# A change to a kernel

A Trainium2 kernel in raw Bass. Each change is traced through the code before it is run; then its result is given, and at the end why.

## The inputs

From the reference program:

~~~python
kernel_name = 'mk_adaln_ffn_d1_seqx_r4_f74301'
_drawn_inputs = setup_inputs
def setup_inputs(seed: int=0):
    np.random.seed(seed)
    _w = jnp.asarray
    def _rec_inputs():
        import jax
        import jax.numpy as jnp
        _rk = jax.random.key(seed)
        x = -1.394e-06 + 0.9999 * jax.random.normal(jax.random.fold_in(_rk, 1), (16, 256, 512), jnp.float32)
        _lenS = 256 - jax.random.randint(jax.random.fold_in(_rk, 7), (16,), 0, max(1, 256 // 4) + 1, jnp.int32)
        _lenS2 = 256 - jax.random.randint(jax.random.fold_in(_rk, 8), (16,), 0, max(1, 256 // 4) + 1, jnp.int32)
        cond_2048 = -0.00499425 + 1.0058 * jax.random.normal(jax.random.fold_in(_rk, 11), (16, 512), jnp.float32)
        return (x, cond_2048)
    x, cond_2048 = _rec_inputs()
    def _L0_cond_setup():
        import jax, jax.numpy as jnp
        import numpy as np
        B, T, D = (16, 128, 512)
        key = jax.random.key(seed)
        k0, k1, k2, k3 = jax.random.split(key, 4)
        scale = 1.0 / np.sqrt(D)
        return {'initial_state': jax.random.normal(k0, (B, D), jnp.float32), 'inputs': jax.random.normal(k1, (B, T, D), jnp.float32), 'W_ih': jax.random.normal(k2, (D, 3 * D), jnp.float32) * scale, 'W_hh': jax.random.normal(k3, (D, 3 * D), jnp.float32) * scale, 'b_ih': jnp.zeros((3 * D,), jnp.float32), 'b_hh': jnp.zeros((3 * D,), jnp.float32)}
    _L0_cond_all = _L0_cond_setup()
    _L0_cond_in = {k: v for k, v in _L0_cond_all.items() if k in ('W_ih', 'W_hh', 'b_ih', 'b_hh')}
    del _L0_cond_all
    def _L0_ffn_setup():
        import jax, jax.numpy as jnp
        import numpy as np
        IN_F, OUT_F = (512, 512)
        N_EXPERTS, RANK, TOP_K = (8, 128, 2)
        key = jax.random.key(seed)
        k_x, k_r, k_a, k_b = jax.random.split(key, 4)
        hidden_states = jax.random.normal(k_x, (4, 1024, IN_F), dtype=jnp.float32)
        router_w = jax.random.normal(k_r, (IN_F, N_EXPERTS), dtype=jnp.float32) * IN_F ** (-0.5)
        Wa = jax.random.normal(k_a, (N_EXPERTS, IN_F, RANK), dtype=jnp.float32) * IN_F ** (-0.5)
        Wb = jax.random.normal(k_b, (N_EXPERTS, RANK, OUT_F), dtype=jnp.float32) * RANK ** (-0.5)
        return {'hidden_states': hidden_states, 'router_w': router_w, 'Wa': Wa, 'Wb': Wb}
    _L0_ffn_all = _L0_ffn_setup()
    _L0_ffn_in = {k: v for k, v in _L0_ffn_all.items() if k in ('router_w', 'Wa', 'Wb')}
    del _L0_ffn_all
    return {'x': x, 'cond_2048': cond_2048, 'L0_cond_W_ih': _L0_cond_in['W_ih'], 'L0_cond_W_hh': _L0_cond_in['W_hh'], 'L0_cond_b_ih': _L0_cond_in['b_ih'], 'L0_cond_b_hh': _L0_cond_in['b_hh'], 'L0_ffn_router_w': _L0_ffn_in['router_w'], 'L0_ffn_Wa': _L0_ffn_in['Wa'], 'L0_ffn_Wb': _L0_ffn_in['Wb']}
def setup_inputs(seed=0):
    import zlib
    import numpy as np
    out = dict(_drawn_inputs(seed))
    spreads = {'L0_cond_b_ih': (0.0, 0.1), 'L0_cond_b_hh': (0.0, 0.1)}
    factors = {}
    for name, (base, spread) in spreads.items():
        noise = np.random.default_rng([zlib.crc32(name.encode()), seed]).standard_normal(out[name].shape)
        drawn = base * np.exp(spread * noise) if base else spread * noise
        out[name] = jnp.asarray(drawn.astype(out[name].dtype))
    for name, factor in factors.items():
        out[name] = (out[name] * factor).astype(out[name].dtype)
    return out
~~~

## The kernel

This version passes the check below. Parts that the changes do not touch are left out, as marked.

~~~python
from contextlib import ExitStack
import concourse.bass as bass
from concourse import mybir
F32 = mybir.dt.float32
F16 = mybir.dt.float16
U32 = mybir.dt.uint32
ALU = mybir.AluOpType
ACT = mybir.ActivationFunctionType
P = 128
PART_SCALE = 128.0
# ... lines 11 to 17 stand in the diff
        eng.wait_ge(sem, value)
def gru_moe_kernel(nc, x, cond, W_ih, W_hh, b_ih, b_hh, router_w, Wa, Wb, out):
    B, T, D = x.shape
    NE, _, R = Wa.shape
# ... lines 22 to 36 stand in the diff
    def after(step, us):
        while us > 0:
            us -= STEP_US if step < T else ITEM_US
            step += 1
# ... lines 41 to 67 stand in the diff
        def sb(name, shape, dt=F32):
            return ctx.enter_context(nc.sbuf_tensor(name, shape, dt))
        def ps(name, shape):
            return ctx.enter_context(nc.psum_tensor(name, shape, F32))
        def sem(name):
            return ctx.enter_context(nc.semaphore(name))
        whh32 = sb("whh32", [P, K, 3, K, P])
        wih32 = sb("wih32", [P, K, 3, D])
        ih_place = wih32[:, :, :, :].rearrange("p k g n -> p (k g n)")
# ... lines 77 to 81 left out
        whh = sb("whh", [P, 2, K, K, 3 * P], F16)
        wx = sb("wx", [P, 2, K, K, 2 * P], F16)
        win = sb("win", [P, 2, K, K, P], F16)
        W_WORDS = 2 * (K * R + D)
        wab = sb("wab", [P, NE, W_WORDS], F16)
        wa = wab[:, :, 0:2 * K * R].rearrange("p e (w k r) -> p e w k r", w=2, k=K)
        wb = wab[:, :, 2 * K * R:W_WORDS].rearrange("p e (w n) -> p e w n", w=2)
# ... lines 89 to 97 left out
        step_rows = sb("step_rows", [P, 2])
# ... lines 99 to 107 left out
        XIN, XS = 3, 3
        cond_sb = sb("cond_sb", [P, P])
        cond_t = sb("cond_t", [P, K, 32])
        xin = sb("xin", [P, XIN, D])
        x128 = sb("x128", [P, D])
        xh = sb("xh", [P, 2, 2, D], F16)
        xs = sb("xs", [P, XS, 2, K, P], F16)
        gi_n = sb("gi_n", [P, 2, K, P])
        HB = 3
        st = sb("st", [P, K, 32], F16)
        hparts = sb("hparts", [P, HB, K, S, 32], F16)
        hist = sb("hist", [P, HB, K, S, B])
        tr = sb("tr", [P, 3 * K, 32])
# ... lines 121 to 129 left out
        hf = sb("hf", [P, 2, K, P], F16)
# ... lines 131 to 163 left out
        slots = sb("slots", [P, NB, 2], U32)
        ended = sb("ended", [P, MOST, NE])
        ended4 = sb("ended4", [P, MOST, 4])
        ended2 = sb("ended2", [P, MOST, 2])
# ... lines 168 to 186 stand in the diff
        STATE_TILES = [max(N_TILES[i::2]) for i in range(2)]
        state_rows = [nc.dram_tensor(f"state_rows{i}", [STATE_TILES[i] * P, 2 * D], F16, kind="Internal").ap()
                      for i in range(2)]
        out_rows = [nc.dram_tensor(f"out_rows{c}", [nt * P, D], F32, kind="Internal").ap()
# ... lines 191 to 206 stand in the diff
            return obank if m < LAST else last_o[(m - LAST) % len(last_o)]
# ... lines 208 to 220 left out
        weights_split = sem("weights_split")
# ... lines 222 to 228 left out
        xlo_ready = sem("xlo_ready")
        x_turned = [sem(f"x{i}_turned") for i in range(2)]
# ... lines 231 to 239 stand in the diff
        z_summed = sem("z_summed")
# ... lines 241 to 248 left out
        both_parts_ready = sem("both_parts_ready")
# ... lines 250 to 257 left out
        rank_read = sem("rank_read")
        hft_turned = [sem(f"hft{i}_turned") for i in range(2)]
# ... lines 260 to 263 left out
        wts_ready = sem("wts_ready")
        plan_const = sem("plan_const")
        plan_step = sem("plan_step")
        cleared = [sem(f"cleared{i}") for i in range(2)]
        scattered = [sem(f"scattered{i}") for i in range(2)]
        table_stored = sem("table_stored")
        tile_w_loaded = [sem(f"tile_w{i}_loaded") for i in range(RING)]
        tile_x_loaded = [sem(f"tile_x{i}_loaded") for i in range(RING)]
        y_done = sem("y_done")
        yhi_ready = sem("yhi_ready")
        ylo_ready = sem("ylo_ready")
        o_done = sem("o_done")
        rbuf_ready = sem("rbuf_ready")
        rbuf_stored = [sem(f"rbuf{i}_stored") for i in range(2)]
        got_loaded = [sem(f"got{i}_loaded") for i in range(2)]
        left_loaded = [sem(f"left{i}_loaded") for i in range(2)]
        sum_step = sem("sum_step")
        comb_step = sem("comb_step")
        acc_done = sem("acc_done")
        out_sent = [sem(f"out{i}_sent") for i in range(2)]
        N_CONST = 18
        TOP_STEPS, RN_STEPS, PLAN_STEPS = 2, 2, 24
        SPLITS = []
# ... lines 287 to 322 left out
        def splits_before(n):
            return sum(len(SPLITS[i][4]) for i in range(n))
# ... lines 325 to 335 left out
        def _(sp):
# ... lines 337 to 363 left out
            def clear(i, t):
                sp.dma_start(state_rows[i][t * P:(t + 1) * P, :], nothing[:, :]).then_inc(cleared[i], 16)
            def load_tile(t):
                c = chunk_of_tile(t)
                row = (t - FIRST_TILE[c]) * P
                if t == FIRST_TILE[c]:
# ... lines 370 to 392 stand in the diff
                    sp.dma_start(whh32[32 * j:32 * j + 32, k, :, :, :].rearrange("p g j c -> p (g j c)"),
# ... lines 394 to 426 left out
            for n in range(STEPS):
# ... lines 428 to 436 left out
                if b < NB and s == 0 and b > FIRST:
                    load_x(b)
                if s == S - 1 and b < NB:
# ... lines 440 to 454 stand in the diff
        def _(pool):
            nc.gpsimd.memset(cond_sb[:, :], 0.0).then_inc(consts_ready, 1)
            nc.gpsimd.memset(bias_h[:, :, :], 0.0)
            nc.gpsimd.memset(bias_i[:, :, :], 0.0)
            nc.gpsimd.memset(bias_n[:, :], 0.0).then_inc(consts_ready, 1)
            nc.gpsimd.memset(st[:, :, :], 0.0).then_inc(consts_ready, 1)
# ... lines 461 to 506 left out
            def choose(f):
# ... lines 508 to 512 left out
                wait(pool, chosen_ready, 2 * f)
                nc.gpsimd.tensor_copy(top_no[:, :], top_at[:, :]).then_inc(gap_ready, 1)
                pool.wait_ge(gap_ready, 3 * (f + 1))
# ... lines 516 to 522 stand in the diff
                                            ).then_inc(both_ready, 1)
                    pool.wait_ge(both_ready, f + 1)
                    if f in FIRST_BLOCK:
                        nc.gpsimd.tensor_copy(so_far[:, f, :], both[:, :]).then_inc(so_far_ready, 1)
                    else:
                        pool.wait_ge(so_far_ready, f)
                        nc.gpsimd.tensor_tensor(so_far[:, f, :], so_far[:, f - 1, :], both[:, :], ALU.add
                                                ).then_inc(so_far_ready, 1)
# ... lines 531 to 536 stand in the diff
                r0, most = f * RN_STEPS, NORM_FLOOR * PROD_SCALE
                pool.wait_ge(ssum_ready, f + 1)
                nc.gpsimd.tensor_scalar(normf[:, :], ssum[:, :], PROD_SCALE, most * most, ALU.mult, ALU.max
                                        ).then_inc(rnorm_step, 1)
                pool.wait_ge(rnorm_step, r0 + 1)
                wait(pool, wt_ready, f)
                nc.gpsimd.tensor_tensor(rnorm[:, :], normf[:, :], root_pow[:, :], ALU.pow).then_inc(rnorm_step, 1)
# ... lines 544 to 557 stand in the diff
                counts = rank[:, b1 - 1, NE:2 * NE]
                def sum_eight(to, by_two, by_four, of, step):
                    pool.wait_ge(plan_step, step)
                    nc.gpsimd.tensor_tensor(by_four, of[:, :, 0:4], of[:, :, 4:8], ALU.add).then_inc(plan_step, 1)
                    pool.wait_ge(plan_step, step + 1)
# ... lines 563 to 601 left out
                sum_eight(owner[:, 0:nt], ended2[:, 0:nt, :], ended4[:, 0:nt, :], ended[:, 0:nt, :], step + 19)
                pool.wait_ge(plan_step, step + 22)
                nc.gpsimd.tensor_scalar(owner_row[:, 0:nt], owner[:, 0:nt], float(NE - 1), float(P), ALU.min, ALU.mult
                                        ).then_inc(plan_step, 1)
# ... lines 606 to 628 stand in the diff
            def gather(f):
                wait(pool, sum_step, 2 * (f - 1))
                t1 = FIRST_TILE[chunk_of[f] + 1]
# ... lines 632 to 639 left out
            for n in range(STEPS):
                if n % S == X_AT + 1 and n // S + FIRST < NB:
# ... lines 642 to 662 stand in the diff
                act.dma_start(wih32[:, k, :, :].rearrange("p g n -> p (g n)"), W_ih[k * P:(k + 1) * P, :]
                              ).then_inc(wih_loaded[k], 16)
            def split_win(k):
# ... lines 666 to 669 left out
                nc.scalar.activation(x128[:, :], wih32[:, k, 2, :], ACT.Copy, scale=PART_SCALE).then_inc(win_scaled, 1)
            def split_weights(n):
                loaded, count, src, hi, _ = SPLITS[n]
                act.wait_ge(loaded, count)
# ... lines 674 to 680 stand in the diff
                wait(act, x_turned[b % 2], 32 * ((b - FIRST) // 2))
                nc.scalar.activation(xh[:, b % 2, 0, :], xin[:, b % XIN, :], ACT.Copy, scale=PART_SCALE
                                     ).then_inc(xhi_ready, 1)
            def scale_x(b):
                wait(act, xlo_ready, b)
                act.wait_ge(win_split, K)
                nc.scalar.activation(x128[:, :], xin[:, b % XIN, :], ACT.Copy, scale=PART_SCALE).then_inc(x_scaled, 1)
# ... lines 688 to 696 stand in the diff
                                     bias=bias_n_scaled[:, m:m + 1]).then_inc(gi_ready, 1)
# ... lines 698 to 701 left out
            def gru_step(n):
                act.wait_ge(rh_summed, n + 1)
                nc.scalar.activation(rr[:, :], pre[:, RG, :, :].rearrange("p k b -> p (k b)"), ACT.Sigmoid,
                                     scale=1 / PROD_SCALE).then_inc(r_ready, 1)
                act.wait_ge(z_summed, n + 1)
                zpre = pre[:, ZG, :, :].rearrange("p k b -> p (k b)")
                nc.scalar.activation(zz[:, :, :].rearrange("p k b -> p (k b)"), zpre, ACT.Sigmoid,
                                     scale=1 / PROD_SCALE).then_inc(z_ready, 1)
                nc.scalar.activation(omz[:, :], zpre, ACT.Sigmoid, scale=-1 / PROD_SCALE)
# ... lines 711 to 716 stand in the diff
                    act.wait_ge(logits_done, f)
                    act.wait_ge(hft_turned[(f - 1) % 2], 16 * ((f - 1) // 2 + 1))
                nc.scalar.activation(hf[:, part, :, :].rearrange("p k (s b) -> p (k s) b", b=B),
# ... lines 720 to 725 left out
            def weigh(f):
# ... lines 727 to 729 left out
                nc.scalar.activation(wt[:, :], gap[:, :], ACT.Sigmoid, scale=rnorm[:, :]).then_inc(wt_ready, 1)
            def split_y(m):
                act.wait_ge(y_done, m + 1)
                wait(act, o_done, m - 1)
# ... lines 734 to 744 stand in the diff
                    split_y(item_at[n])
                if n + 2 < T:
                    seed(n + 2)
# ... lines 748 to 759 stand in the diff
# ... lines 760 to 781 left out
# ... lines 782 to 789 stand in the diff
                copy_high(n)
                beside(n)
            for n in range(T, STEPS):
                beside(n)
        @block.vector
        def _(dve):
# ... lines 796 to 802 stand in the diff
                for src, hi, lo in SPLITS[n][4]:
                    nc.vector.scalar_tensor_tensor(out=lo, in0=src, scalar=PART_SCALE, in1=hi, op0=ALU.mult,
                                                   op1=ALU.subtract).then_inc(weights_split, 1)
# ... lines 806 to 830 left out
            def prepare_state():
# ... lines 832 to 834 left out
# ... lines 835 to 853 stand in the diff
                                        ALU.add).then_inc(z_summed, 1)
                dve.wait_ge(r_ready, n + 1)
                nc.vector.tensor_tensor(rhn[:, :, :].rearrange("p k b -> p (k b)"), rr[:, :],
                                        pre[:, HN, :, :].rearrange("p k b -> p (k b)"), ALU.mult).then_inc(rhn_ready, 1)
# ... lines 858 to 888 left out
            def sum_rows(f):
# ... lines 890 to 892 left out
                dve.wait_ge(wts_ready, f + 1)
                wait(dve, sum_step, 2 * f)
                nc.vector.scalar_tensor_tensor(out=acc[:, :], in0=got[2 * i], scalar=wts[:, f, 0:1], in1=left[i][:, :],
                                               op0=ALU.mult, op1=ALU.add).then_inc(sum_step, 1)
# ... lines 897 to 911 stand in the diff
                if n in item_at:
                    split_y(item_at[n])
                if n in route_at[5]:
# ... lines 915 to 922 stand in the diff
# ... lines 923 to 938 left out
        def _(pe):
            def turned(b, k, part):
# ... lines 941 to 950 stand in the diff
                if b < FIRST:
                    pe.wait_ge(xlo_ready, b + 1)
                else:
                    pe.wait_ge(x_turned[b % 2], 32 * ((b - FIRST) // 2 + 1))
            def pair_part(p, half):
# ... lines 956 to 961 stand in the diff
                                         bias_row[rows, :, :].rearrange("p g c -> p (g c)"), start=True, stop=False,
                                         skip_group_check=True, tile_position=(32 * j, 32 * j))
                    wait_turned(b)
                for k in (2 * half, 2 * half + 1):
                    for ph, pw in TERMS:
                        for j in range(K):
                            mm = nc.tensor.matmul(bank[32 * j:32 * j + 32, P:3 * P], turned(b, k, ph)[:, t0:t0 + 2 * B],
                                                  wx[:, pw, k, j, :], start=False, stop=(k == K - 1),
                                                  skip_group_check=True)
                if half:
                    mm.then_inc(pair_done, 1)
            def n_part(b, m, half):
                for i in range(6 * half, 6 * half + 6):
                    k, (ph, pw) = i // len(TERMS), TERMS[i % len(TERMS)]
                    if i == 0:
                        wait_turned(b)
                        wait(pe, gi_ready, K * b + m if b else m - 1)
# ... lines 979 to 985 stand in the diff
                    mm.then_inc(gi_done, 1)
            def state_part(n):
                g = gates[n % 2]
                prior = hparts[:, past(n - 1), :, (n - 1) % S, :]
                pe.wait_ge(seeded, n + 1)
# ... lines 991 to 1004 stand in the diff
                pe.wait_ge(hf_ready, 2 * (f + 1))
                wait(pe, top_step, f * TOP_STEPS)
# ... lines 1007 to 1013 stand in the diff
                        mm = nc.tensor.matmul(nbank[:, P:P + NE], hf[:, ph, k, :], rw[:, pw, k, :],
                                              start=(n == 0 and f >= NB - 2), stop=(n == 3 * K - 1),
                                              skip_group_check=True)
                        n += 1
                mm.then_inc(logits_done, 1)
            def count_ranks(f):
# ... lines 1020 to 1025 left out
                if not first:
                    pe.wait_ge(so_far_ready, f)
                    mm = nc.tensor.matmul(nbank[:, n0:n0 + NE], all_ones[:, :], so_far[:, f - 1, :], start=False,
                                          stop=True, skip_group_check=True)
                if last:
                    pe.wait_ge(so_far_ready, f + 1)
                    mm = nc.tensor.matmul(nbank[:, n0 + NE:n0 + 2 * NE], all_ones[:, :], so_far[:, f, :], start=False,
                                          stop=True, skip_group_check=True)
# ... lines 1034 to 1050 stand in the diff
            def expert_up(m):
                pe.wait_ge(ylo_ready, m + 1)
# ... lines 1053 to 1066 stand in the diff
                i, s = n // S, n % S
                if n in item_at:
                    expert_down(item_at[n])
                if i + 1 < NB:
                    n_part(i + 1, s // 2, s % 2)
# ... lines 1072 to 1091 stand in the diff
            pe.wait_ge(win_split, K)
            for m in range(K):
                n_part(0, m, 0)
# ... lines 1095 to 1103 stand in the diff
                beside(n)
            for n in range(T, STEPS):
# ... lines 1106 to 1108 left out
def kernel(**inputs):
# ... lines 1110 to 1114 left out
    for name in _INS:
        a = np.ascontiguousarray(inputs[name])
        arrays[f"in_{name}"] = a
        args.append(nc.dram_tensor(f"in_{name}", a.shape, mybir.dt.from_np(a.dtype), kind="ExternalInput").ap())
    shape = inputs['x'].shape
    args.append(nc.dram_tensor("out_0", shape, F32, kind="ExternalOutput").ap())
    gru_moe_kernel(nc, *args)
    return run_bass_kernel_spmd(nc, [arrays], core_ids=[0]).results[0]["out_0"]
~~~

## The check

Each version is built for the chip and then run in the instruction-level simulator with its race detector on. The run must end, and the outputs must be finite and agree with the reference within bounds. A version can fail by a data race, a semaphore race, a deadlock, NaN or inf, wrong values, a read of memory that it has not written, or a refusal by the build. The simulator fills memory that was never written with NaN and refuses most reads of bytes that still belong to an earlier tile.

## Change 1, to the kernel above

~~~diff
--- before.py
+++ after.py
@@ -11,7 +11,8 @@
 PROD_SCALE = PART_SCALE * PART_SCALE
 TERMS = ((0, 0), (0, 1), (1, 0))
 NORM_FLOOR = 1e-12
-CHUNKS = (7, 6, 4, 4, 4, 4, 2)
+CHUNKS = (6, 5, 5, 5, 4, 4)
+DENSE = 3
 HN, RG, ZG = 0, 1, 2
 def wait(eng, sem, value):
     if value > 0:
@@ -22,15 +23,15 @@
     K = D // P
     S = P // B
     NB = T // S
-    AHEAD = 4
+    AHEAD = 3
     FIRST = 3
     assert B * 2 == 32 and R == P and D == K * P and K == 4 and NE == S == 8
-    assert sum(CHUNKS) == NB - 1
+    assert sum(CHUNKS) == NB - DENSE
     N_TILES = [2 * nb + NE - 1 for nb in CHUNKS]
     FIRST_TILE = [sum(N_TILES[:c]) for c in range(len(CHUNKS) + 1)]
     FIRST_BLOCK = [sum(CHUNKS[:c]) for c in range(len(CHUNKS) + 1)]
     TILES, MOST = FIRST_TILE[-1], max(N_TILES)
-    ITEMS = TILES + NE
+    ITEMS = TILES + DENSE * NE
     chunk_of = [c for c, nb in enumerate(CHUNKS) for _ in range(nb)]
     def at(f, s):
         return (f + 1) * S + s if f < NB - 1 else T + 2 * s
@@ -41,27 +42,38 @@
         return step
     STEP_US, ITEM_US = 3.7, 1.3
     PLAN_AT = [at(FIRST_BLOCK[c + 1] - 1, 4) for c in range(len(CHUNKS))]
-    item_step, gather_step = [], {}
+    item_step, tile_of, dense_of, gather_step = [], {}, {}, {}
     step = read = 0
     for c, nb in enumerate(CHUNKS):
-        step = max(step, after(PLAN_AT[c], 8 + 2.4 * nb + 8))
-        step += step % 2 if step < T else 0
-        for _ in range(N_TILES[c]):
+        step = max(step, after(PLAN_AT[c], 10 + STEP_US * nb + 10))
+        for t in range(FIRST_TILE[c], FIRST_TILE[c + 1]):
+            step += step % 2 if step < T else 0
+            tile_of[len(item_step)] = t
             item_step.append(step)
             step += 2 if step < T else 1
+            while step >= T and len(dense_of) < min(DENSE * NE, 2 * sum(item_step[m] >= T for m in tile_of)):
+                dense_of[len(item_step)] = len(dense_of)
+                item_step.append(step)
+                step += 1
         read = max(read, after(item_step[-1] + 2, 4))
         for f in range(FIRST_BLOCK[c], FIRST_BLOCK[c + 1]):
             gather_step[f] = read
             read = after(read, 5)
-    for _ in range(NE):
+    while len(dense_of) < DENSE * NE:
+        dense_of[len(item_step)] = len(dense_of)
         item_step.append(step)
         step += 1
     STEPS = max(step, max(gather_step.values())) + 8
     item_at = {n: m for m, n in enumerate(item_step)}
+    tile_at = {item_step[m]: t for m, t in tile_of.items()}
+    dense_at = {item_step[m]: d for m, d in dense_of.items()}
+    item_of_tile = {t: m for m, t in tile_of.items()}
+    item_of_dense = {d: m for m, d in dense_of.items()}
     gather_at = {n: f for f, n in gather_step.items()}
     plan_at = {n: c for c, n in enumerate(PLAN_AT)}
+    scatter_at = {after(PLAN_AT[c], 10) + i: FIRST_BLOCK[c] + i for c, nb in enumerate(CHUNKS) for i in range(nb)}
     route_at = [{at(f, s): f for f in range(NB)} for s in range(S)]
-    assert len(item_at) == ITEMS and len(gather_at) == NB - 1
+    assert len(item_at) == ITEMS and len(gather_at) == NB - DENSE and len(tile_of) == TILES
     x_blocks = x.rearrange("b (n t) d -> n t b d", t=S)
     out_blocks = out.rearrange("b (n t) d -> n t b d", t=S)
     with ExitStack() as ctx:
@@ -168,19 +180,19 @@
         owner = sb("owner", [P, MOST])
         owner_row = sb("owner_row", [P, MOST])
         w_rows = sb("w_rows", [P, TILES], U32)
-        HFT, RING = 8, 3
+        HFT, RING = 8, 4
         def carve(place, n0, count, words, dt):
             cut = [place[:, n0 + i * words:n0 + (i + 1) * words] for i in range(count)]
             return [c.bitcast(F16) for c in cut] if dt == F16 else cut
         hft = carve(hh_place, 2 * NE * R, HFT, D, F16)
         tile_w = carve(ih_place, 0, RING, W_WORDS // 2, F16)
         tile_x = carve(ih_place, RING * W_WORDS // 2, RING, D, F16)
-        rbuf = carve(ih_place, RING * (W_WORDS // 2 + D), 2, D, F32)
+        rbuf = [sb(f"rbuf{i}", [P, D]) for i in range(2)]
         got = carve(hh_place, 0, 4, D, F32)
         nothing = sb("nothing", [P, 2 * D], F16)
         left = [sb(f"left{i}", [P, D]) for i in range(2)]
         pick_w = sb("pick_w", [P, 2, NE])
-        comb = sb("comb", [P, NE])
+        comb = sb("comb", [P, DENSE, NE])
         y = sb("y", [P, 2, 2, P], F16)
         acc = sb("acc", [P, D])
         last_acc = sb("last_acc", [P, D])
@@ -191,16 +203,15 @@
                     for c, nt in enumerate(N_TILES)]
         w_table = nc.dram_tensor("w_table", [NE * P, W_WORDS], F16, kind="Internal").ap()
         gates = [ps(f"gates{i}", [P, 4 * P]) for i in range(2)]
+        zbank = ps("zbank", [P, 4 * P])
         pairs = [ps(f"pairs{i}", [P, 4 * P]) for i in range(2)]
         nbank = ps("nbank", [P, 4 * P])
         ybank = ps("ybank", [P, 4 * P])
         obank = ps("obank", [P, 4 * P])
-        rbank = ps("rbank", [P, 4 * P])
-        first_banks = [obank, ybank, rbank]
-        last_y, last_o = [ybank, rbank], [obank] + pairs + [gates[1]]
+        last_y, last_o = [ybank, zbank], [obank] + pairs + [gates[1]]
         LAST = min(m for m in range(ITEMS) if item_step[m] >= T - 1)
         def n_at(b, m):
-            return rbank if b == 0 and m % 2 else nbank
+            return ybank if b == 0 and m % 2 else nbank
         def y_at(m):
             return ybank if m < LAST else last_y[(m - LAST) % 2]
         def o_at(m):
@@ -231,9 +242,11 @@
         pair_done = sem("pair_done")
         primed = sem("primed")
         seeded = sem("seeded")
+        z_seeded = sem("z_seeded")
         gi_done = sem("gi_done")
         gi_ready = sem("gi_ready")
-        gates_done = sem("gates_done")
+        rh_done = sem("rh_done")
+        z_done = sem("z_done")
         rh_turned = sem("rh_turned")
         rh_summed = sem("rh_summed")
         z_turned = sem("z_turned")
@@ -370,23 +383,25 @@
                     wait_scattered(sp, c)
                 if t < RING:
                     sp.wait_ge(weights_split, splits_before(len(SPLITS)))
-                wait(sp, y_done, t - RING + 1)
+                if t >= RING:
+                    sp.wait_ge(y_done, item_of_tile[t - RING] + 1)
                 sp.dma_start_transpose(tile_x[t % RING].rearrange("p (g t) -> p g t", g=2 * K),
                                        state_rows[c % 2][row:row + P, :]).then_inc(tile_x_loaded[t % RING], 16)
             def store_tile(t):
                 c = chunk_of_tile(t)
                 row = (t - FIRST_TILE[c]) * P
                 sp.wait_ge(rbuf_ready, t + 1)
-                sp.dma_start(out_rows[c][row:row + P, :], rbuf[t % 2]).then_inc(rbuf_stored[t % 2], 16)
+                sp.dma_start(out_rows[c][row:row + P, :], rbuf[t % 2][:, :]).then_inc(rbuf_stored[t % 2], 16)
             def load_left(f):
                 wait(sp, out_sent[f % 2], 16 * (f // 2))
                 sp.dma_start(left[f % 2][:, :], x_blocks[f]).then_inc(left_loaded[f % 2], 16)
             def store(f):
                 sp.wait_ge(sum_step, 2 * (f + 1))
                 sp.dma_start(out_blocks[f], left[f % 2][:, :]).then_inc(out_sent[f % 2], 16)
-            def store_last():
-                sp.wait_ge(acc_done, NE)
-                sp.dma_start(out_blocks[NB - 1], xin[:, (NB - 1) % XIN, :]).then_inc(out_sent[(NB - 1) % 2], 16)
+            def store_dense(i):
+                f = NB - DENSE + i
+                sp.wait_ge(acc_done, NE * (i + 1))
+                sp.dma_start(out_blocks[f], xin[:, f % XIN, :]).then_inc(out_sent[f % 2], 16)
             def load_hh(k):
                 for j in range(K):
                     d0 = j * P + k * 32
@@ -440,15 +455,16 @@
                     turn_x(b)
                 if n in route_at[2]:
                     turn_states(route_at[2][n])
-                if item_at.get(n + 4, ITEMS) < TILES:
-                    load_tile(item_at[n + 4])
-                if item_at.get(n - 2, ITEMS) < TILES:
-                    store_tile(item_at[n - 2])
+                if n + 6 in tile_at:
+                    load_tile(tile_at[n + 6])
+                if n - 2 in tile_at:
+                    store_tile(tile_at[n - 2])
+                if dense_at.get(n - 2, 0) % NE == NE - 1:
+                    store_dense(dense_at[n - 2] // NE)
                 if n - SUM in gather_at:
                     store(gather_at[n - SUM])
                 if n in gather_at:
                     load_left(gather_at[n])
-            store_last()
             for i in range(2):
                 sp.wait_ge(out_sent[i], 16 * (NB // 2))
         @block.gpsimd
@@ -516,7 +532,7 @@
                 for t in range(2):
                     nc.gpsimd.tensor_scalar(chosen[:, f, t, :], expert_no[:, :], top_no[:, t:t + 1], None, ALU.is_equal
                                             ).then_inc(chosen_ready, 1)
-                if f < NB - 1:
+                if f < NB - DENSE:
                     pool.wait_ge(chosen_ready, 2 * (f + 1))
                     wait(pool, rank_done, f)
                     nc.gpsimd.tensor_tensor(both[:, :], chosen[:, f, 0, :], chosen[:, f, 1, :], ALU.add
@@ -531,6 +547,8 @@
             def add_parts(f):
                 pool.wait_ge(hft_turned[f % 2], 16 * (f // 2 + 1))
                 wait(pool, ssum_ready, f)
+                if f < NB - 1:
+                    pool.wait_ge(both_parts_ready, 2 * (at(f, 4) + 2))
                 nc.gpsimd.tensor_tensor(hsum[:, :], hft[f % HFT][:, 0:D], hft[f % HFT][:, D:2 * D], ALU.add
                                         ).then_inc(hsum_ready, 1)
             def invert_norm(f):
@@ -544,14 +562,15 @@
             def scale_weights(f):
                 pool.wait_ge(wt_ready, f + 1)
                 nc.gpsimd.tensor_scalar(wts[:, f, :], wt[:, :], 1 / PROD_SCALE, None, ALU.mult).then_inc(wts_ready, 1)
-            def combine():
-                f = NB - 1
-                pool.wait_ge(wts_ready, NB)
+            def combine(i):
+                f = NB - DENSE + i
+                pool.wait_ge(wts_ready, f + 1)
+                wait(pool, comb_step, 3 * i)
                 for t in range(2):
                     nc.gpsimd.tensor_scalar(pick_w[:, t, :], chosen[:, f, t, :], wts[:, f, t:t + 1], None, ALU.mult
                                             ).then_inc(comb_step, 1)
-                pool.wait_ge(comb_step, 2)
-                nc.gpsimd.tensor_tensor(comb[:, :], pick_w[:, 0, :], pick_w[:, 1, :], ALU.add).then_inc(comb_step, 1)
+                pool.wait_ge(comb_step, 3 * i + 2)
+                nc.gpsimd.tensor_tensor(comb[:, i, :], pick_w[:, 0, :], pick_w[:, 1, :], ALU.add).then_inc(comb_step, 1)
             def plan(c):
                 b0, b1, nb, nt = FIRST_BLOCK[c], FIRST_BLOCK[c + 1], CHUNKS[c], N_TILES[c]
                 step = PLAN_STEPS * c
@@ -606,23 +625,25 @@
                 pool.wait_ge(plan_step, step + 23)
                 nc.gpsimd.tensor_scalar(w_rows[:, FIRST_TILE[c]:FIRST_TILE[c + 1]], owner_row[:, 0:nt], own_row[:, :],
                                         None, ALU.add).then_inc(plan_step, 1)
-            def scatter(c):
-                pool.wait_ge(plan_step, PLAN_STEPS * (c + 1))
-                if c < 2:
-                    pool.wait_ge(cleared[c], 16 * STATE_TILES[c])
-                else:
-                    for t in range(FIRST_TILE[c - 1] - RING, FIRST_TILE[c - 1]):
-                        pool.wait_ge(tile_x_loaded[t % RING], 16 * (t // RING + 1))
-                for f in range(FIRST_BLOCK[c], FIRST_BLOCK[c + 1]):
-                    pool.wait_ge(hft_turned[f % 2], 16 * (f // 2 + 1))
-                    for t in range(2):
-                        nc.gpsimd.indirect_dma_start(
-                            state_rows[c % 2][:, :], bass.IndirectOffsetOnAxis(slots[:, f, t:t + 1], 0), hft[f % HFT], None
-                        ).then_inc(scattered[c % 2], 16)
+            def scatter(f):
+                c = chunk_of[f]
+                if f in FIRST_BLOCK:
+                    pool.wait_ge(plan_step, PLAN_STEPS * (c + 1))
+                    if c < 2:
+                        pool.wait_ge(cleared[c], 16 * STATE_TILES[c])
+                    else:
+                        for t in range(FIRST_TILE[c - 1] - RING, FIRST_TILE[c - 1]):
+                            pool.wait_ge(tile_x_loaded[t % RING], 16 * (t // RING + 1))
+                pool.wait_ge(hft_turned[f % 2], 16 * (f // 2 + 1))
+                for t in range(2):
+                    nc.gpsimd.indirect_dma_start(
+                        state_rows[c % 2][:, :], bass.IndirectOffsetOnAxis(slots[:, f, t:t + 1], 0), hft[f % HFT], None
+                    ).then_inc(scattered[c % 2], 16)
             def load_weights(t):
                 if t == 0:
                     pool.wait_ge(table_stored, 16 * NE)
-                wait(pool, o_done, t - RING + 1)
+                if t >= RING:
+                    pool.wait_ge(o_done, item_of_tile[t - RING] + 1)
                 nc.gpsimd.indirect_dma_start(
                     tile_w[t % RING], None, w_table[:, :], bass.IndirectOffsetOnAxis(w_rows[:, t:t + 1], 0)
                 ).then_inc(tile_w_loaded[t % RING], 16)
@@ -642,21 +663,22 @@
                     split_x(n // S + FIRST)
                 if n in route_at[2]:
                     choose(route_at[2][n])
-                if item_at.get(n + 4, ITEMS) < TILES:
-                    load_weights(item_at[n + 4])
-                if n in plan_at:
-                    plan(plan_at[n])
-                    scatter(plan_at[n])
+                if n + 6 in tile_at:
+                    load_weights(tile_at[n + 6])
                 if n in gather_at:
                     gather(gather_at[n])
+                if n in scatter_at:
+                    scatter(scatter_at[n])
                 if n in route_at[4]:
                     add_parts(route_at[4][n])
                 if n in route_at[5]:
                     invert_norm(route_at[5][n])
                 if n in route_at[6]:
                     scale_weights(route_at[6][n])
-                    if route_at[6][n] == NB - 1:
-                        combine()
+                    if route_at[6][n] >= NB - DENSE:
+                        combine(route_at[6][n] - NB + DENSE)
+                if n in plan_at:
+                    plan(plan_at[n])
         @block.scalar
         def _(act):
             for k in range(K):
@@ -674,7 +696,7 @@
                 nc.scalar.activation(hi, src, ACT.Copy, scale=PART_SCALE).then_inc(hi_split, 1)
             def split_first(b):
                 act.wait_ge(first_turned, b + 1)
-                nc.scalar.activation(xs[:, b, 0, :, :].rearrange("p k t -> p (k t)"), first_banks[b][:, :], ACT.Copy,
+                nc.scalar.activation(xs[:, b, 0, :, :].rearrange("p k t -> p (k t)"), obank[:, :], ACT.Copy,
                                      scale=PART_SCALE).then_inc(xhi_ready, 1)
             def split_x(b):
                 act.wait_ge(xin_loaded[b % 2], 16 * ((b - FIRST) // 2 + 1))
@@ -688,9 +710,15 @@
             def seed(n):
                 q = n % 2
                 act.wait_ge(pair_done, n // 2 + 1)
-                wait(act, z_turned, n - 1)
-                nc.scalar.activation(gates[n % 2][:, 0:3 * P], pairs[n // 2 % 2][:, 0:3 * P], ACT.Copy,
+                wait(act, rh_turned, n - 1)
+                nc.scalar.activation(gates[n % 2][:, 0:2 * P], pairs[n // 2 % 2][:, 0:2 * P], ACT.Copy,
                                      scale=step_rows[:, q:q + 1]).then_inc(seeded, 1)
+            def seed_z(n):
+                q = n % 2
+                act.wait_ge(pair_done, n // 2 + 1)
+                wait(act, z_turned, n)
+                nc.scalar.activation(zbank[:, 0:P], pairs[n // 2 % 2][:, 2 * P:3 * P], ACT.Copy,
+                                     scale=step_rows[:, q:q + 1]).then_inc(z_seeded, 1)
             def add_gi_bias(b, m):
                 act.wait_ge(gi_done, K * b + m + 1)
                 nc.scalar.activation(gi_n[:, b % 2, m, :], n_at(b, m)[:, 0:P], ACT.Identity,
@@ -711,6 +739,8 @@
                 act.wait_ge(npre_ready, n + 1)
                 nc.scalar.activation(nn[:, :], npre[:, :, :].rearrange("p k b -> p (k b)"), ACT.Tanh,
                                      scale=1 / PROD_SCALE).then_inc(n_ready, 1)
+                if n + 1 < T:
+                    seed_z(n + 1)
             def gather_states(f, part):
                 act.wait_ge(both_parts_ready, 2 * ((f + 1) * S + 1))
                 if f:
@@ -734,11 +764,9 @@
                 nc.scalar.activation(y[:, m % 2, 0, :], y_at(m)[:, 0:P], ACT.Copy, scale=1 / PART_SCALE
                                      ).then_inc(yhi_ready, 1)
             def read_rows(t):
-                act.wait_ge(o_done, t + 1)
+                act.wait_ge(o_done, item_of_tile[t] + 1)
                 wait(act, rbuf_stored[t % 2], 16 * (t // 2))
-                if t == 0:
-                    act.wait_ge(weights_split, splits_before(len(SPLITS)))
-                nc.scalar.activation(rbuf[t % 2], o_at(t)[:, :], ACT.Copy).then_inc(rbuf_ready, 1)
+                nc.scalar.activation(rbuf[t % 2][:, :], o_at(item_of_tile[t])[:, :], ACT.Copy).then_inc(rbuf_ready, 1)
             def beside(n):
                 i, s = n // S, n % S
                 if n in item_at:
@@ -748,12 +776,12 @@
                 for part in range(2):
                     if n in route_at[part]:
                         gather_states(route_at[part][n], part)
-                if n in route_at[3] and n < T:
+                if route_at[3].get(n, NB) < NB - DENSE:
                     read_rank(route_at[3][n])
                 if s % 2 and i + 1 < NB:
                     add_gi_bias(i + 1, s // 2)
-                if item_at.get(n - 1, ITEMS) < TILES:
-                    read_rows(item_at[n - 1])
+                if n - 1 in tile_at:
+                    read_rows(tile_at[n - 1])
                 if n in route_at[6]:
                     weigh(route_at[6][n])
                 if s == X_AT and i + FIRST < NB:
@@ -782,8 +810,9 @@
             add_gi_bias(0, 3)
             copy_high(-1)
             act.wait_ge(consts_ready, N_CONST)
-            act.wait_ge(primed, 2)
+            act.wait_ge(primed, 3)
             seed(0)
+            seed_z(0)
             seed(1)
             for n in range(T):
                 gru_step(n)
@@ -796,7 +825,7 @@
             def split_first(b):
                 hi, lo = [xs[:, b, part, :, :].rearrange("p k t -> p (k t)") for part in range(2)]
                 dve.wait_ge(xhi_ready, b + 1)
-                nc.vector.scalar_tensor_tensor(out=lo, in0=first_banks[b][:, :], scalar=PART_SCALE, in1=hi,
+                nc.vector.scalar_tensor_tensor(out=lo, in0=obank[:, :], scalar=PART_SCALE, in1=hi,
                                                op0=ALU.mult, op1=ALU.subtract).then_inc(xlo_ready, 1)
             def split_weights(n):
                 dve.wait_ge(hi_split, n + 1)
@@ -835,19 +864,20 @@
                 nc.vector.tensor_scalar(hist[:, past(-1), :, S - 1, :], cond_t[:, :, 0:B], PART_SCALE, None, ALU.mult
                                         ).then_inc(h_ready, 1)
                 dve.wait_ge(h_ready, 1)
-                dve.wait_ge(primed, 2)
+                dve.wait_ge(primed, 3)
                 nc.vector.tensor_copy(st[:, :, 0:B], hist[:, past(-1), :, S - 1, :]).then_inc(hhi_ready, 1)
                 dve.wait_ge(hhi_ready, 1)
                 high_low(-1)
             def gru_step(n):
                 g = gates[n % 2]
-                dve.wait_ge(gates_done, n + 1)
+                dve.wait_ge(rh_done, n + 1)
                 nc.vector.transpose(tr[:, 0:2 * K, :].rearrange("p k c -> p (k c)"), g[:, 0:2 * P]
                                     ).then_inc(rh_turned, 1)
                 dve.wait_ge(rh_turned, n + 1)
                 nc.vector.tensor_tensor(pre[:, 0:2, :, :].rearrange("p g k b -> p (g k) b"), tr[:, 0:2 * K, 0:B],
                                         tr[:, 0:2 * K, B:2 * B], ALU.add).then_inc(rh_summed, 1)
-                nc.vector.transpose(tr[:, 2 * K:3 * K, :].rearrange("p k c -> p (k c)"), g[:, 2 * P:3 * P]
+                dve.wait_ge(z_done, n + 1)
+                nc.vector.transpose(tr[:, 2 * K:3 * K, :].rearrange("p k c -> p (k c)"), zbank[:, 0:P]
                                     ).then_inc(z_turned, 1)
                 dve.wait_ge(z_turned, n + 1)
                 nc.vector.tensor_tensor(pre[:, ZG, :, :], tr[:, 2 * K:3 * K, 0:B], tr[:, 2 * K:3 * K, B:2 * B],
@@ -897,15 +927,17 @@
                 dve.wait_ge(sum_step, 2 * f + 1)
                 nc.vector.scalar_tensor_tensor(out=left[i][:, :], in0=got[2 * i + 1], scalar=wts[:, f, 1:2],
                                                in1=acc[:, :], op0=ALU.mult, op1=ALU.add).then_inc(sum_step, 1)
-            def add_expert(e):
-                own = xin[:, (NB - 1) % XIN, :]
-                dve.wait_ge(o_done, TILES + e + 1)
+            def add_expert(d):
+                i, e = d // NE, d % NE
+                own = xin[:, (NB - DENSE + i) % XIN, :]
+                dve.wait_ge(o_done, item_of_dense[d] + 1)
                 if e == 0:
-                    dve.wait_ge(comb_step, 3)
-                wait(dve, acc_done, e)
-                nc.vector.scalar_tensor_tensor(out=own if e == NE - 1 else last_acc[:, :], in0=o_at(TILES + e)[:, :],
-                                               scalar=comb[:, e:e + 1], in1=own if e == 0 else last_acc[:, :],
-                                               op0=ALU.mult, op1=ALU.add).then_inc(acc_done, 1)
+                    dve.wait_ge(comb_step, 3 * (i + 1))
+                wait(dve, acc_done, d)
+                nc.vector.scalar_tensor_tensor(out=own if e == NE - 1 else last_acc[:, :],
+                                               in0=o_at(item_of_dense[d])[:, :], scalar=comb[:, i, e:e + 1],
+                                               in1=own if e == 0 else last_acc[:, :], op0=ALU.mult, op1=ALU.add
+                                               ).then_inc(acc_done, 1)
             def beside(n):
                 if n in route_at[2]:
                     rank_experts(route_at[2][n])
@@ -915,8 +947,8 @@
                     sum_squares(route_at[5][n])
                 if n - SUM in gather_at:
                     sum_rows(gather_at[n - SUM])
-                if item_at.get(n - 1, 0) >= TILES:
-                    add_expert(item_at[n - 1] - TILES)
+                if n - 1 in dense_at:
+                    add_expert(dense_at[n - 1])
                 if n == 0:
                     split_first(2)
                 if 0 <= n - 1 - LATE < len(SPLITS) - N_GRU_SPLITS:
@@ -941,10 +973,9 @@
                 return xs[:, b % XS, part, k, :]
             def turn_first(b):
                 pe.wait_ge(first_loaded[b], 16)
-                if b == 2:
-                    pe.wait_ge(gi_ready, K)
+                wait(pe, xlo_ready, b)
                 for k in range(K):
-                    mm = nc.tensor.transpose(first_banks[b][:, k * P:(k + 1) * P], xin[:, b, k * P:(k + 1) * P],
+                    mm = nc.tensor.transpose(obank[:, k * P:(k + 1) * P], xin[:, b, k * P:(k + 1) * P],
                                              ident[:, :])
                 mm.then_inc(first_turned, 1)
             def wait_turned(b):
@@ -956,6 +987,7 @@
                 bank, b, t0 = pairs[p % 2], 2 * p // S, 2 * p % S * B
                 if half == 0:
                     wait(pe, seeded, 2 * (p - 1))
+                    wait(pe, z_seeded, 2 * (p - 1))
                     for j in range(K):
                         rows = slice(32 * j, 32 * j + 2)
                         nc.tensor.matmul(bank[32 * j:32 * j + 32, 0:3 * P], scale_rows[rows, :],
@@ -979,7 +1011,7 @@
                     if b >= 2 and m == 1 and i == 6:
                         pe.wait_ge(top_step, (b - 1) * TOP_STEPS)
                     if b >= 2 and m == 2 and i == 0:
-                        pe.wait_ge(rank_read, b - 1)
+                        pe.wait_ge(rank_read, min(b - 1, NB - DENSE))
                     mm = nc.tensor.matmul(n_at(b, m)[:, 0:P], win[:, pw, k, m, :], turned(b, k, ph),
                                           start=(i == 0), stop=(i == 11), skip_group_check=True)
                 if half:
@@ -991,14 +1023,25 @@
                 pe.wait_ge(hhi_ready, n + 1)
                 for k in range(K):
                     for j in range(K):
-                        nc.tensor.matmul(g[32 * j:32 * j + 32, 0:3 * P], st[:, k, :], whh[:, 1, k, j, :],
+                        nc.tensor.matmul(g[32 * j:32 * j + 32, 0:2 * P], st[:, k, :], whh[:, 1, k, j, 0:2 * P],
                                          start=False, stop=False, skip_group_check=True)
                 pe.wait_ge(both_parts_ready, 2 * (n + 1))
                 for k in range(K):
                     for j in range(K):
-                        mm = nc.tensor.matmul(g[32 * j:32 * j + 32, 0:3 * P], prior[:, k, :], whh[:, 0, k, j, :],
+                        mm = nc.tensor.matmul(g[32 * j:32 * j + 32, 0:2 * P], prior[:, k, :], whh[:, 0, k, j, 0:2 * P],
                                               start=False, stop=(k == K - 1), skip_group_check=True)
-                mm.then_inc(gates_done, 1)
+                mm.then_inc(rh_done, 1)
+                pe.wait_ge(z_seeded, n + 1)
+                for k in range(K):
+                    for j in range(K):
+                        nc.tensor.matmul(zbank[32 * j:32 * j + 32, 0:P], st[:, k, :], whh[:, 1, k, j, 2 * P:3 * P],
+                                         start=False, stop=False, skip_group_check=True)
+                for k in range(K):
+                    for j in range(K):
+                        mm = nc.tensor.matmul(zbank[32 * j:32 * j + 32, 0:P], prior[:, k, :],
+                                              whh[:, 0, k, j, 2 * P:3 * P], start=False, stop=(k == K - 1),
+                                              skip_group_check=True)
+                mm.then_inc(z_done, 1)
             def logits(f):
                 if f == 0:
                     pe.wait_ge(weights_split, splits_before(N_RW_SPLITS))
@@ -1007,7 +1050,7 @@
                 if f == NB - 2:
                     pe.wait_ge(gi_ready, K * NB)
                 if f:
-                    pe.wait_ge(rank_read, f)
+                    pe.wait_ge(rank_read, min(f, NB - DENSE))
                 n = 0
                 for k in range(K):
                     for ph, pw in TERMS:
@@ -1034,17 +1077,21 @@
                 mm.then_inc(rank_done, 1)
             def expert_down(m):
                 wait(pe, ylo_ready, m if m <= LAST else m - 1)
-                if m < TILES:
-                    pe.wait_ge(tile_w_loaded[m % RING], 16 * (m // RING + 1))
-                    pe.wait_ge(tile_x_loaded[m % RING], 16 * (m // RING + 1))
+                if m == LAST + 1:
+                    pe.wait_ge(z_turned, T)
+                if m in tile_of:
+                    t = tile_of[m]
+                    pe.wait_ge(tile_w_loaded[t % RING], 16 * (t // RING + 1))
+                    pe.wait_ge(tile_x_loaded[t % RING], 16 * (t // RING + 1))
                 n = 0
                 for k in range(K):
                     for ph, pw in TERMS:
-                        if m < TILES:
+                        if m in tile_of:
                             w0, x0 = (pw * K + k) * R, (ph * K + k) * P
-                            weight, rows = tile_w[m % RING][:, w0:w0 + R], tile_x[m % RING][:, x0:x0 + P]
+                            weight, rows = tile_w[t % RING][:, w0:w0 + R], tile_x[t % RING][:, x0:x0 + P]
                         else:
-                            weight, rows = wa[:, m - TILES, pw, k, :], hf[:, ph, k, :]
+                            f, e = NB - DENSE + dense_of[m] // NE, dense_of[m] % NE
+                            weight, rows = wa[:, e, pw, k, :], hparts[:, f % HB, k, :, ph * B:(ph + 1) * B]
                         mm = nc.tensor.matmul(y_at(m)[:, 0:P], weight, rows, start=(n == 0), stop=(n == 3 * K - 1))
                         n += 1
                 mm.then_inc(y_done, 1)
@@ -1053,14 +1100,18 @@
                 ago = m - 1 if m <= LAST else m - len(last_o)
                 if m > LAST and ago < LAST:
                     pe.wait_ge(seeded, T)
-                    pe.wait_ge(z_turned, T)
-                if ago >= TILES:
-                    pe.wait_ge(acc_done, ago - TILES + 1)
-                else:
-                    wait(pe, rbuf_ready, ago + 1)
+                    pe.wait_ge(z_seeded, T)
+                    pe.wait_ge(rh_turned, T)
+                if ago in dense_of:
+                    pe.wait_ge(acc_done, dense_of[ago] + 1)
+                elif ago in tile_of:
+                    pe.wait_ge(rbuf_ready, tile_of[ago] + 1)
                 for n, (ph, pw) in enumerate(TERMS):
-                    w0 = 2 * K * R + pw * D
-                    weight = tile_w[m % RING][:, w0:w0 + D] if m < TILES else wb[:, m - TILES, pw, :]
+                    if m in tile_of:
+                        w0 = 2 * K * R + pw * D
+                        weight = tile_w[tile_of[m] % RING][:, w0:w0 + D]
+                    else:
+                        weight = wb[:, dense_of[m] % NE, pw, :]
                     mm = nc.tensor.matmul(o_at(m)[:, :], y[:, m % 2, ph, :], weight, start=(n == 0), stop=(n == 2))
                 mm.then_inc(o_done, 1)
             def beside(n):
@@ -1072,20 +1123,22 @@
                 if n - 1 in item_at:
                     expert_up(item_at[n - 1])
                 if n + AHEAD < T:
-                    pair_part((n + AHEAD) // 2, n % 2)
+                    pair_part((n + AHEAD) // 2, (n + 1) % 2)
                 if n in route_at[2]:
                     logits(route_at[2][n])
-                if n in route_at[3] and n < T:
+                if route_at[3].get(n, NB) < NB - DENSE:
                     count_ranks(route_at[3][n])
                 if n == 0:
                     turn_first(2)
             pe.wait_ge(consts_ready, N_CONST)
             zeros = st[:, :, :].rearrange("p k c -> p (k c)")
             for g in gates:
-                for c in range(3):
-                    mm = nc.tensor.matmul(g[:, c * P:(c + 1) * P], zeros, zeros, start=(c == 0), stop=(c == 2),
+                for c in range(2):
+                    mm = nc.tensor.matmul(g[:, c * P:(c + 1) * P], zeros, zeros, start=(c == 0), stop=(c == 1),
                                           skip_group_check=True)
                 mm.then_inc(primed, 1)
+            nc.tensor.matmul(zbank[:, 0:P], zeros, zeros, start=True, stop=True, skip_group_check=True
+                             ).then_inc(primed, 1)
             pe.wait_ge(ident_step, 2)
             turn_first(0)
             turn_first(1)
@@ -1095,9 +1148,9 @@
                 n_part(0, m, 1)
             pe.wait_ge(bias_step, 7)
             pe.wait_ge(weights_split, splits_before(N_IH_SPLITS))
-            for p in range(AHEAD // 2):
-                pair_part(p, 0)
-                pair_part(p, 1)
+            pair_part(0, 0)
+            pair_part(0, 1)
+            pair_part(1, 0)
             pe.wait_ge(weights_split, splits_before(N_GRU_SPLITS))
             for n in range(T):
                 state_part(n)
~~~

### Trace

1. The diff in order.
 - Constants: `CHUNKS` becomes (6,5,5,5,4,4), `DENSE = 3`, `AHEAD` 4→3.
 - Schedule: plan, scatter, tile, dense and gather steps are recomputed, with maps `tile_of`, `dense_of`, `item_of_tile`, `item_of_dense`.
 - Memory: `RING` 3→4, `rbuf` becomes own SBUF tensors, `comb` gains a block axis, and `zbank` replaces `rbank`.
 - Semaphores: `z_seeded`, `rh_done` and `z_done` are added; `gates_done` goes.
 - SP: `load_tile`, `store_tile`, `store_dense` on `out_sent[f % 2]`; the load lead goes 4→6.
 - Pool: `add_parts` gains a wait, `combine(i)`, `scatter(f)` per block, `plan` at the end of the step.
 - ACT: `split_first` on `obank`, `seed` and `seed_z`, `read_rows`.
 - DVE: z is transposed from `zbank`; `add_expert(d)`.
 - PE: `turn_first`, `pair_part`, `state_part` in two parts, rank limits, dense weights with `hparts`, bank waits, priming.

2. PSUM: gates 2, zbank, pairs 2, nbank, ybank, obank make 8 banks of 2 KiB. That fills PSUM exactly.

3. First transposes share `obank`. `turn_first(1)` has `wait(pe, xlo_ready, 1)`. The DVE read that gives xlo follows ACT's through `xhi_ready`, so both reads end first. `n_part(0,1)` writes `ybank`; `n_part(0,3)` waits for `gi_ready` 2, which covers that bank's read.

4. Is each pair ready for its seed? The prologue does pair 0 and half 0 of pair 1. Then n=0 gives (1, half 1), n=1 (2,0), n=2 (2,1), n=252 (127,1). ACT's `seed(2)` at n=0 needs `pair_done` 2, which PE makes in its own `beside(0)`. Half 0 of pair 2 waits for seeded and z_seeded 2, so both readers of `pairs[0]` are done.

5. z path. `seed_z(n+1)` waits for `z_turned` n+1, so the single bank has been read. PE's z matmuls wait for `z_seeded` n+1, issued in ACT's step n-1, so no cycle forms. Could `st` or `hparts` be overwritten under the z matmuls? The new state needs `z_summed`, behind `z_done`. The Trainium skill's PSUM page says ACT writes do not change has_written; the priming matmul sets the bits over `zbank[:, 0:P]`, and no later start in that bank precedes the tail. The seed is therefore accumulated.
 `seed(n)` waits for `rh_turned` n-1, exactly the reader of step n-2.

6. Schedule by hand: NB=32, N_TILES 19,17,17,17,15,15, TILES 100, ITEMS 124. PLAN_AT is 52, 92, 132, 172, 204, 236. First tile items are at 64, 104, 144, 184, 218, 248. Tile 88 is at 254, tile 89 at 256 = LAST. Then come two dense items per tile: 257, 258, 260, ... Tile 99 is at 286, and dense 22 and 23 at 289 and 290. Block 29's last dense is at 267, block 30's at 279, block 31's at 290.

7. Can scatter deadlock? Chunk 4's first scatter is at Pool 207 and needs tile 69, loaded at SP 210. That load needs y of tile 65, item step 208, weights issued at Pool 202. SP's turn_x is at s=7, so nothing printed at SP 208–210 needs Pool after 207. SP 212 then waits for Pool 210. Chunk 5: Pool 239 needs tile 84, SP 240, y of tile 80 at 238. These chains run forward. For chunk 0, SP 58 waits for Pool 60, whose scatter precedes `add_parts`. The clears and the guard in `turn_states` are left out.

8. `add_parts` waits for 2*(at(f,4)+2), the end of recurrence step at(f,4), at most 252. That step does not consume this Pool result; it is a delay only.

9. Rank limits: blocks 0..28 make 29 rank reads, and `min(..., NB - DENSE)` caps at 29. Logits of blocks 30 and 31 have their own start; block 29 still overlaps `n_part(31)`.

10. Dense operands: slots 29%3=2, 30%3=0, 31%3=1 of `hparts` all survive. Block 31's first dense item is at 281, after `logits(31)` at 260 has waited for both hf parts. The moving slice is 8 by 16 = 128 columns; whether the builder takes it against a flat 128-column output is not printed. `comb[:, i, e:e+1]` waits for 3*(i+1). `last_acc` is chained through `acc_done` d. The `xin` slots are 2, 0, 1, distinct.

11. Tail banks: dense item 90 takes `zbank` after `z_turned` T. Banks from `last_o` wait for seeded, z_seeded and rh_turned T. Item 93 returns to `obank` after `rbuf_ready` of item 89. These close on their printed waits.

12. Does `out_sent` still count what `load_left` expects? The wait is `wait(sp, out_sent[f % 2], 16 * (f // 2))`, correct only if same-parity stores come in block order. Gather steps for chunk 5 start after item_step[-1]=288: after(290, 4) = 294, then 298, 302, 306 for blocks 25, 26, 27, 28. But `store_dense` for block 29 is at SP 269, block 30 at 281, block 31 at 292, all before block 25 is even loaded.

13. Follow parity 1. Before 294 the stores are blocks 1,3,...,23, twelve, plus dense 29 and 31: 14*16 = 224. `load_left(27)` at 302 waits for 16*13 = 208, meant to include `store(25)`. Dense 29 and 31 already meet it. `store(25)` reads `left[1]`; `load_left(27)` writes `left[1]`. Does another wait order them? `store(25)` waits for `sum_step` 52, before its read. `load_left` has no other wait, and a later `store(26)` waits for `sum_step` 54. The Trainium skill's DMA page says two DMAs on one queue are not ordered and that the completion semaphore is the order available. The wait on `out_sent` does not order the write and the read.

14. Parity 0 likewise: `load_left(28)` wants 14*16 = 224. Blocks 0..24 give 13 and dense 30 gives the 14th, so that count does not need `store(26)`. Also `load_left(25)` wants 192, twelve, which dense 29 could supply in place of block 23. That is also a semaphore ambiguity, though those stores are far apart in time and issued in order on one queue. Earlier chunks reload before step 269 and are sound.

15. Weighing: the z split, banks, scatter and dense operands close on printed lines. The fault is the reuse of `out_sent` by dense stores that run ahead of blocks 25–28. It exists on every schedule: the counts 208 and 224 are reached without stores 25 and 26. The forecast is a data race on `left[1]` and `left[0]`; a report as a semaphore race is the nearest alternative.

Verdict before the run: it fails with a data race (chance of passing: 13 in 100).

### Result

The version failed with a semaphore race.

~~~text
SemaphoreRace: SP (I-986) waits for semaphore $200 out1_sent >= 192, which can be met by SP (I-934) (incremented it to 192) and also by SP (I-984) (incremented it to 224): on hardware the wait may pass after either.
~~~

## Trying a fix

Steps 12 to 14 found this fault. The wait for 192 on `out1_sent` is `load_left(25)`; the increment to 192 is likely `store(23)` and the one to 224 `store_dense` for block 31. A repair must keep dense stores out of `out_sent` and count both kinds at the end.

~~~diff
--- before.py
+++ after.py
@@ -295,4 +295,5 @@
         acc_done = sem("acc_done")
         out_sent = [sem(f"out{i}_sent") for i in range(2)]
+        dense_sent = sem("dense_sent")
         N_CONST = 18
         TOP_STEPS, RN_STEPS, PLAN_STEPS = 2, 2, 24
@@ -402,5 +403,5 @@
                 f = NB - DENSE + i
                 sp.wait_ge(acc_done, NE * (i + 1))
-                sp.dma_start(out_blocks[f], xin[:, f % XIN, :]).then_inc(out_sent[f % 2], 16)
+                sp.dma_start(out_blocks[f], xin[:, f % XIN, :]).then_inc(dense_sent, 16)
             def load_hh(k):
                 for j in range(K):
@@ -467,5 +468,6 @@
                     load_left(gather_at[n])
             for i in range(2):
-                sp.wait_ge(out_sent[i], 16 * (NB // 2))
+                sp.wait_ge(out_sent[i], 16 * ((NB - DENSE + 1 - i) // 2))
+            sp.wait_ge(dense_sent, 16 * DENSE)
         @block.gpsimd
         def _(pool):
~~~

`out_sent` now counts only the stores from `left`, so 208 at `load_left(27)` needs `store(25)` and 224 at `load_left(28)` needs `store(26)`. The final counts are 15 and 14 stores, 240 and 224, and `dense_sent` reaches 48 only when all three dense stores have ended. The risks are one more semaphore and a second fault in left-out guards, such as slot reuse of `hft`; both look smaller than the repair's gain. Chance of passing: 80 in 100.

The patched version passed the check.

The pass confirms that the dense stores' surplus on `out_sent` was the fault and that no second one was hidden behind it in the simulator; the patched version was not run on a chip. The patch cures the fault. Keeping the dense stores out of `out_sent` was not the only possible repair, as the try's "must" suggests: by the rule below, dense stores ordered after the waits of every `load_left` could have kept the semaphore. The dense stores still leave at their own steps with no wait added between stores, so it gives up no overlap, only one more semaphore. No hunk was tested alone.

## Why change 1 failed

A wait for at least a count of DMA increments is sound against an uncounted increment only if that increment is ordered after the wait, or after the increments that the wait counted. The dense stores are ordered after neither. The Trainium skill's DMA page gives the same hazard: DMAs in flight on one semaphore can fill each other's count.

On a chip, at block 25 the distance makes harm improbable (not run). Before the change, `store_last()` followed the whole loop, behind every `load_left`.

The trace in hindsight. Steps 12 to 14 reached the shared semaphore with the right counts, but the forecast named the wrong failure. Step 14 met the reported wait, block 25's 192, called it "a semaphore ambiguity", and set it aside because the stores are "far apart in time and issued in order on one queue". Neither is an ordering: step 13 had just stated that two DMAs on one queue are not ordered, and `store_dense` has no wait on `out_sent`.

In SP's program order the load of block 25 comes before those of blocks 27 and 28, so the semaphore race is met first. Step 15 ranked a forecast buffer overlap above it. The patched version removes the fault.

Step 7 named the wrong tiles, though this did not change the forecast. `range(FIRST_TILE[c - 1] - RING, FIRST_TILE[c - 1])` with `FIRST_TILE` 0, 19, 36, 53, 70, 85, 100 ends at tile 52 for chunk 4 and at tile 69 for chunk 5, not at tiles 69 and 84. Those are the last tiles of chunk c - 2, which used the same `state_rows[c % 2]`. Their items stand at steps 176 and 216, so SP loads them at 170 and 210, well before Pool 207 and 239.

To carry over. When a change adds a DMA that increments a semaphore already counted by buffer-reuse waits, list every increment and check, for each wait, that every increment it does not count is ordered after the wait or after the increments that it counts. Issue order on one queue is not such an ordering. Unordered surplus increments are a semaphore race before any buffer overlap needs to be shown.
